# A change to a kernel

A Trainium2 kernel in raw Bass. Each change is traced through the code before it is run; then its result is given, and at the end why.

## The inputs

From the reference program:

~~~python
kernel_name = 'mk_adj_resnorm_d1_adj_r2_1f7e69'
_drawn_inputs = setup_inputs
def setup_inputs(seed: int=0):
    np.random.seed(seed)
    _w = jnp.asarray
    def _rec_inputs():
        import jax
        import jax.numpy as jnp
        _gk = jax.random.key(seed)
        x = -0.0001071 + 1.001 * jax.random.normal(jax.random.fold_in(_gk, 1), (8, 1500, 64), jnp.float32)
        _w = (1.0 + jnp.arange(1500, dtype=jnp.float32)) ** (-0.5)
        _w = _w / _w.mean()
        _pij = jnp.clip(0.0106667 * _w[:, None] * _w[None, :], 0.0, 1.0)
        _a = jax.random.uniform(jax.random.fold_in(_gk, 2), (8, 1500, 1500)) < _pij
        _af = _a.astype(jnp.float32)
        adj = _af
        return (x, adj)
    x, adj = _rec_inputs()
    def _L0_gnn_setup():
        import jax, jax.numpy as jnp
        import numpy as np
        B, N, F = (2, 1500, 64)
        H, OUT, ATT = (4, 16, 16)
        DENSITY = 0.01
        key = jax.random.key(seed)
        ks = jax.random.split(key, 6)
        h = jax.random.normal(ks[0], (B, N, F), dtype=jnp.float32)
        a = (jax.random.uniform(ks[1], (B, N, N)) < DENSITY).astype(jnp.float32)
        glorot = lambda k, shape: jax.random.uniform(k, shape, jnp.float32, -1.0, 1.0) * jnp.sqrt(6.0 / (shape[-2] + shape[-1]))
        kernel = glorot(ks[2], (H, F, OUT))
        attention_kernel = glorot(ks[3], (H, F, ATT))
        attention_kernel_2 = glorot(ks[4], (H, F, ATT))
        bias = jax.random.normal(ks[5], (1, 1, H, OUT), dtype=jnp.float32) * 0.01
        return {'h': h, 'a': a, 'kernel': kernel, 'attention_kernel': attention_kernel, 'attention_kernel_2': attention_kernel_2, 'bias': bias}
    _L0_gnn_all = _L0_gnn_setup()
    _L0_gnn_in = {k: v for k, v in _L0_gnn_all.items() if k in ('kernel', 'attention_kernel', 'attention_kernel_2', 'bias')}
    del _L0_gnn_all
    return {'x': x, 'adj': adj, 'L0_gnn_kernel': _L0_gnn_in['kernel'], 'L0_gnn_attention_kernel': _L0_gnn_in['attention_kernel'], 'L0_gnn_attention_kernel_2': _L0_gnn_in['attention_kernel_2'], 'L0_gnn_bias': _L0_gnn_in['bias']}
def setup_inputs(seed=0):
    import zlib
    import numpy as np
    out = dict(_drawn_inputs(seed))
    spreads = {}
    factors = {'L0_gnn_bias': 7.56}
    for name, (base, spread) in spreads.items():
        noise = np.random.default_rng([zlib.crc32(name.encode()), seed]).standard_normal(out[name].shape)
        drawn = base * np.exp(spread * noise) if base else spread * noise
        out[name] = jnp.asarray(drawn.astype(out[name].dtype))
    for name, factor in factors.items():
        out[name] = (out[name] * factor).astype(out[name].dtype)
    return out
~~~

## The kernel

This version passes the check below. Parts that the changes do not touch are left out, as marked.

~~~python
from contextlib import ExitStack
import concourse.bass as bass
from concourse import mybir
F32 = mybir.dt.float32
BF16 = mybir.dt.bfloat16
I32 = mybir.dt.int32
ALU = mybir.AluOpType
ACT = mybir.ActivationFunctionType
AX_X = mybir.AxisListType.X
P = 128
B, N, F, H, D = 8, 1500, 64, 4, 16
T = 125
NT = N // T
SJ = 4
W = SJ * T
NS = NT // SJ
NPAD = 1536
UNITS = H * NT
UB = NS * UNITS
BANKS = 6
PROBS = 4
LOWS = 3
LEAKS = 3
VALUES_LAG = 12
KINDS = "adeadaed"
LIFT_LAG = 2
RELU_LEAD = 2
ADD_LAG = 0
COMBINE_LAG = 4
HF = H * D
OW = 32
BIG = 2.0 ** 100
GAIN = 4.0
LOW = 0.05
HIGH = 0.25
EPS = 1e-5
SELF_PART = (0, 0, 1, 1, 0, 2)
OTHER_PART = (0, 1, 0, 1, 2, 0)
KR = D * len(SELF_PART)
SAFE = 60.0
ROOT_STEPS = 3
ROOT = 3 + 3 * ROOT_STEPS
NEWTON = NS + ROOT - 1
SPLITS = 6 * NS
MAXIMA = NT * H
PARTS = 7
CONSTS = 10
STACK_DMAS = 2 * len(SELF_PART)
XT_ROUNDS = 2
PROJ_ROUNDS = XT_ROUNDS + NS
VALS_ROUNDS = PROJ_ROUNDS + 2
PREP_ROUNDS = VALS_ROUNDS + 3
ROUNDS = PREP_ROUNDS + NS
PREP_AT = [36, 40, 44, 48, 52, 56, 60, 84, 88, 92]
TAKE_LAG = -1
OUT_AT = 16
FINISH_AT = (7, 17, 19, 21, 23, 25, 27, 29, 39)
CENTER_AT = 30
ROOT_AT = 63
SCALE_AT = 64
_USES = [n for _, n in sorted([(u, n) for n, u in enumerate(PREP_AT)] + [(UNITS * k + OUT_AT, -1 - k) for k in range(NS)])]
PREP_PLACE = [1 + _USES.index(k) for k in range(PREP_ROUNDS)]
OUT_PLACE = [1 + _USES.index(-1 - k) for k in range(NS)]
OUT_PLACE_LAST = [1, 2, 3]
def kind(u):
    return KINDS[u % len(KINDS)]
def nth(kinds, u):
    return sum(kind(v) in kinds for v in range(u + 1))
DS = [u for u in range(UB) if kind(u) == "d"]
A_UNITS, D_UNITS, E_UNITS = (nth(k, UB - 1) for k in "ade")
def gat_layer(nc, x, adj, w_feat, w_self, w_other, bias, out):
    with ExitStack() as ctx:
        def sb(name, shape, dt):
            return ctx.enter_context(nc.sbuf_tensor(name, shape, dt))
        def sem(name):
            return ctx.enter_context(nc.semaphore(name))
        w_proj = sb("w_proj", [F, 2 * HF], F32)
        w_val = sb("w_val", [F, HF], F32)
        bias_rep = sb("bias_rep", [P, HF], F32)
        ident = sb("ident", [P, P], F32)
        head_sum = sb("head_sum", [P, 2 * H], F32)
        x_sb = [sb(f"x_sb{p}", [P, NT, F], F32) for p in range(2)]
        xT = sb("xT", [F, N], F32)
        proj = sb("proj", [P, N], F32)
        rest = sb("rest", [P, N], F32)
        parts = [sb(f"part{k}", [P, N], BF16) for k in range(3)]
        self_st = [sb(f"self_st{p}", [KR + 3, H, N], BF16) for p in range(2)]
        other_st = [sb(f"other_st{p}", [KR, H, NPAD], BF16) for p in range(2)]
        vals = [sb(f"vals{p}", [P, NT, H, OW], F32) for p in range(2)]
        edges = [sb(f"edges{k}", [P, SJ, NPAD], F32) for k in range(2)]
        edge_w = sb("edge_w", [P, T], BF16)
        probs = sb("probs", [P, PROBS, H, W], F32)
# ... lines 93 to 97 left out
        ob = sb("ob", [P, SJ, HF], F32)
        yb = sb("yb", [P, SJ, HF], F32)
        sq = sb("sq", [P, SJ, HF], F32)
        mean = sb("mean", [P, SJ], F32)
        cent = [sb(f"cent{p}", [P, NT, HF], F32) for p in range(2)]
        var = sb("var", [P, NT], F32)
        rstd = sb("rstd", [P, NT], F32)
        nwt = sb("nwt", [P, NT], F32)
        norm = sb("norm", [P, P], F32)
        norm_t = sb("norm_t", [P, P], F32)
        flag_f = sb("flag_f", [P, 4], F32)
        safe = [sb(f"safe{p}", [1, 1], I32) for p in range(2)]
        row_max = sb("row_max", [P, P], F32)
        row_tmp = sb("row_tmp", [P, P], F32)
        max_part = [sb(f"max_part{k}", [MAXIMA, T], BF16) for k in range(3)]
        shift_w = sb("shift_w", [KR + 3, P], BF16)
        parts_dram = nc.dram_tensor("parts_dram", (3, P, N), BF16).ap()
        z = ctx.enter_context(nc.psum_tensor("z", [P, 6, 512], F32))
        numer = ctx.enter_context(nc.psum_tensor("numer", [P, 512], F32))
        misc = ctx.enter_context(nc.psum_tensor("misc", [P, 512], F32))
        weights_in = sem("weights_in")
        x_in = sem("x_in")
        edges_in = [sem(f"edges_in{k}") for k in range(2)]
        consts = sem("consts")
        misc_full = sem("misc_full")
        misc_free = sem("misc_free")
        splits = sem("splits")
        stacks_in = sem("stacks_in")
# ... lines 126 to 144 left out
        pads = sem("pads")
        ident_ready = sem("ident_ready")
        vals_init = sem("vals_init")
        edges_init = [sem(f"edges_init{k}") for k in range(2)]
        parts_out = sem("parts_out")
        flag = sem("flag")
        safe_ready = sem("safe_ready")
# ... lines 152 to 161 left out
        def at(b, per, n):
            return b * per + n
        def edges_count(b, par, st):
            return (b - par) * (16 * NS // 2) + 16 * ((par * NS + st) // 2 + 1)
        def use(b, n):
            return b * ROUNDS + (PREP_ROUNDS - 1 + n)
        def batches(eng, batch):
            batch(0, 0, first=True)
            with eng.Fori(0, B // 2 - 1) as i:
                batch(2 * i + 1, 1)
                batch(2 * i + 2, 0)
            batch(B - 1, 1, last=True)
        @block.sync
        def _(sp):
            def load_x(b, buf):
                sp.dma_start(x_sb[buf][0:T, :, :],
                             x[b, :, :].rearrange("(j p) f -> p j f", p=T)).then_inc(x_in, 16)
            def load_edges(b, par, st):
                sp.dma_start(edges[(par * NS + st) % 2][0:T, :, 0:N],
                             adj[b, st * W:(st + 1) * W, :].rearrange("(j p) n -> p j n", p=T)
                             ).then_inc(edges_in[(par * NS + st) % 2], 16)
            def stack(buf, k, done, written):
                sp.wait_ge(splits, done + (NS, 3 * NS, 6 * NS)[k])
                sp.dma_start(parts_dram[k, :, :], parts[k][:, :]).then_inc(parts_out, 16)
                sp.wait_ge(parts_out, written + 16 * (k + 1))
                for g in range(len(SELF_PART)):
                    rows = slice(g * D, (g + 1) * D)
                    if SELF_PART[g] == k:
                        sp.dma_start(self_st[buf][rows, :, :],
                                     parts_dram[k, 0:HF, :].rearrange("(h d) n -> d h n", h=H)).then_inc(stacks_in, 16)
                    if OTHER_PART[g] == k:
                        sp.dma_start(other_st[buf][rows, :, 0:N],
                                     parts_dram[k, HF:2 * HF, :].rearrange("(h d) n -> d h n", h=H)
                                     ).then_inc(stacks_in, 16)
# ... lines 196 to 204 left out
            sp.dma_start(bias_rep[:, :],
                         bias.rearrange("a b h d -> (a b) (h d)").broadcast_to([P, HF])).then_inc(weights_in, 16)
            sp.wait_ge(edges_init[0], 1)
            load_edges(0, 0, 0)
            for k in range(3):
                stack(0, k, 0, 0)
            def large_scores(b, par):
                with sp.Fori(0, NT) as t:
                    sp.wait_ge(big_read, at(b, MAXIMA, 1) + t * H)
                    sp.dma_start(rest[0:T, :], adj[b, bass.ts(t, T), :]).then_inc(big_adj_in, 16)
                sp.wait_ge(big_parts, at(b, PARTS, PARTS))
                for k in range(3):
                    sp.dma_start(self_st[par][KR + k:KR + k + 1, :, :].rearrange("p h (j n) -> p (h j) n", n=T),
                                 max_part[k][:, :]).then_inc(shift_in, 16)
            def store(b, par):
                sp.wait_ge(normed, at(b, 1, 2))
                sp.dma_start(out[b, :, :].rearrange("(j p) f -> p j f", p=T),
                             cent[par][0:T, :, :]).then_inc(stored[par], 16)
            def batch(b, par, first=False, last=False):
                sp.wait_ge(safe_ready, at(b, 1, 1))
                sp.sem_inc(gate, 1)
                small = sp.value_load(safe[par][0:1, 0:1], min_val=0, max_val=1)
                with sp.If(small == 0):
                    large_scores(b, par)
                with sp.Else():
                    sp.sem_inc(big_adj_in, 16 * NT)
                    sp.sem_inc(shift_in, 16 * 3)
                for st in range(NS):
                    if first and st == 0:
                        sp.wait_ge(edges_init[1], 1)
                    if not (last and st == NS - 1):
                        sp.wait_ge(expd, at(b, UB, st * UNITS + BANKS))
                        if st == NS - 1:
                            load_edges(b + 1, 1 - par, 0)
                        else:
                            load_edges(b, par, st + 1)
                    if st == 0 and not last:
                        sp.wait_ge(resid, at(b, NS, 1))
                        load_x(b + 1, 1 - par)
                        stack(1 - par, 0, at(b, SPLITS, SPLITS), at(b, 48, 48))
                    if st == 1 and not last:
                        stack(1 - par, 1, at(b, SPLITS, SPLITS), at(b, 48, 48))
                if not last:
                    stack(1 - par, 2, at(b, SPLITS, SPLITS), at(b, 48, 48))
                if not first:
                    store(b - 1, 1 - par)
                if last:
                    store(b, par)
# ... lines 253 to 255 left out
        @block.gpsimd
        def _(pool):
            pool.sem_inc(normed, 1)
            pool.memset(ident[:, :], 0.0).then_inc(consts, 1)
            pool.memset(head_sum[:, :], 1.0).then_inc(consts, 1)
            pool.wait_ge(consts, 2)
            pool.affine_select(out=ident[:, :], in_=ident[:, :], compare_op=ALU.not_equal, fill=1.0, base=0,
                               pattern=[[-1, P]], channel_multiplier=1).then_inc(ident_ready, 1)
            pool.affine_select(out=head_sum[:, :], in_=head_sum[:, :], compare_op=ALU.is_ge, fill=0.0, base=0,
                               pattern=[[-D, 2 * H]], channel_multiplier=1).then_inc(consts, 1)
            pool.memset(edge_w[:, :], 0.0).then_inc(consts, 1)
            pool.wait_ge(consts, 4)
            pool.affine_select(out=head_sum[:, :], in_=head_sum[:, :], compare_op=ALU.is_ge, fill=0.0, base=D - 1,
                               pattern=[[D, 2 * H]], channel_multiplier=-1).then_inc(consts, 1)
            pool.affine_select(out=edge_w[:, :], in_=edge_w[:, :], compare_op=ALU.not_equal, fill=BIG, base=0,
                               pattern=[[-1, T]], channel_multiplier=1).then_inc(consts, 1)
            pool.wait_ge(consts, 6)
            pool.affine_select(out=edge_w[:, :], in_=edge_w[:, :], compare_op=ALU.not_equal, fill=-BIG, base=-T,
                               pattern=[[0, T]], channel_multiplier=1).then_inc(consts, 1)
            for p in range(2):
                pool.memset(other_st[p][:, :, N:NPAD], 0.0).then_inc(consts, 1)
            for m in (norm, norm_t, row_max, row_tmp):
                pool.memset(m[:, :], 0.0).then_inc(pads, 1)
            pool.memset(shift_w[:, :], 1.0).then_inc(consts, 1)
            pool.memset(edges[1][:, :, :], 1.0).then_inc(edges_init[1], 1)
            def split(k, n):
                cols = slice((k % NS) * W, (k % NS + 1) * W)
                step = k // NS
                if k >= NS:
                    pool.wait_ge(splits, n + k - NS + 1)
                if step in (0, 2, 5):
                    src, dst = ((proj, parts[0]), None, (rest, parts[1]), None, None, (rest, parts[2]))[step]
                    pool.sem_inc(gate, 1)
                    pool.tensor_scalar(dst[:, cols], src[:, cols], 1.0, 0.0, ALU.mult, ALU.add).then_inc(splits, 1)
                elif step == 1:
                    pool.tensor_tensor(rest[:, cols], proj[:, cols], parts[0][:, cols],
                                       ALU.subtract).then_inc(splits, 1)
                elif step == 3:
                    pool.tensor_tensor(rest[:, cols], rest[:, cols], parts[1][:, cols],
                                       ALU.subtract).then_inc(splits, 1)
                else:
                    pool.tensor_tensor(proj[:, cols], proj[:, cols], proj[:, cols], ALU.mult).then_inc(splits, 1)
            def center(b, par, st):
                buf = par if st >= 0 else 1 - par
                rows = cent[buf][0:T, st % NS * SJ:(st % NS + 1) * SJ, :]
                pool.wait_ge(mean_ready, at(b, NS, st + 1))
                if st == 0:
                    pool.wait_ge(stored[par], (b - par) * 8 + 16)
                pool.tensor_tensor(rows, yb[0:T, :, :], mean[0:T, :].unsqueeze(2).broadcast_to([T, SJ, HF]),
                                   ALU.subtract).then_inc(centered, 1)
                pool.wait_ge(centered, at(b, NS, st + 1))
                pool.tensor_tensor(sq[0:T, :, :], rows, rows, ALU.mult).then_inc(squared, 1)
            def scale_rows(b, par):
                pool.wait_ge(rstd_ready, at(b, 1, 1))
                pool.tensor_tensor(cent[par][0:T, :, :], cent[par][0:T, :, :],
                                   rstd[0:T, :].unsqueeze(2).broadcast_to([T, NT, HF]), ALU.mult).then_inc(normed, 1)
            def batch(b, par, first=False, last=False):
                if not first:
                    center(b, par, -1)
                if not last:
                    pool.wait_ge(parts_out, at(b, 48, 48))
                    for k in range(SPLITS):
                        if k < NS:
                            pool.wait_ge(misc_free, use(b, PREP_PLACE[XT_ROUNDS + k]) + 1)
                        split(k, at(b, SPLITS, SPLITS))
                center(b, par, 0)
                if not first:
                    scale_rows(b - 1, 1 - par)
                center(b, par, 1)
# ... lines 325 to 328 left out
        def _(pe):
            def xT_round(buf, r, n):
                pe.wait_ge(misc_free, n)
                for k in range(3):
                    j = 6 * r + 2 * k
                    m = nc.tensor.transpose(misc[:, k * T:(k + 1) * T],
                                            x_sb[buf][0:T, j:j + 2, :].rearrange("p j f -> p (j f)"),
                                            ident[0:T, 0:T])
                m.then_inc(misc_full, 1)
            def proj_round(r, n):
                pe.wait_ge(misc_free, n)
                nc.tensor.matmul(misc[:, 0:W], w_proj[:, :], xT[:, r * W:(r + 1) * W],
                                 start=True, stop=True).then_inc(misc_full, 1)
            def vals_round(r, n):
                pe.wait_ge(misc_free, n)
                for c in range(8 * r, min(8 * r + 8, NT)):
                    m = nc.tensor.matmul(misc[0:T, (c - 8 * r) * HF:(c - 8 * r + 1) * HF], xT[:, c * T:(c + 1) * T],
                                         w_val[:, :], start=True, stop=True)
                m.then_inc(misc_full, 1)
            def norms_round(r, n, split_done):
                pe.wait_ge(misc_free, n)
                if r == 0:
                    pe.wait_ge(splits, split_done - NS)
                    for c in range(NT):
                        m = nc.tensor.matmul(misc[0:T, c * 2 * H:(c + 1) * 2 * H], proj[:, c * T:(c + 1) * T],
                                             head_sum[:, :], start=True, stop=True)
                else:
                    m = nc.tensor.transpose(misc[:, 0:P], (norm if r == 1 else norm_t)[:, :], ident[:, :])
                m.then_inc(misc_full, 1)
            def prep_round(buf, r, n, split_done):
                if r < XT_ROUNDS:
                    xT_round(buf, r, n)
                elif r < PROJ_ROUNDS:
                    proj_round(r - XT_ROUNDS, n)
                elif r < VALS_ROUNDS:
                    vals_round(r - PROJ_ROUNDS, n)
                else:
                    norms_round(r - VALS_ROUNDS, n, split_done)
            def out_round(n):
                pe.wait_ge(misc_free, n)
                for j in range(SJ):
                    m = nc.tensor.transpose(misc[0:T, j * P:(j + 1) * P], o_sb[:, j * T:(j + 1) * T], ident[:, :])
                m.then_inc(misc_full, 1)
            pe.wait_ge(ident_ready, 1)
            pe.wait_ge(x_in, 16)
            for r in range(PREP_ROUNDS):
                if r == XT_ROUNDS:
                    pe.wait_ge(weights_in, 64)
                    pe.wait_ge(consts, CONSTS)
                    pe.wait_ge(vals_init, 4)
                prep_round(0, r, r + 1, SPLITS)
            def masks(u, par, start):
                st, c = u // UNITS, (u // H) % NT
                for j in range(SJ):
                    tile = edges[(par * NS + st) % 2][0:T + 1, j, c * T:c * T + P].bitcast(BF16)
                    m = nc.tensor.matmul(z[:, u % BANKS, j * T:(j + 1) * T],
                                         tile.rearrange("p (n two) -> p n two", two=2)[:, :, 1],
                                         edge_w[0:T + 1, :], start=start and j == 0, stop=not start,
                                         skip_group_check=True)
                return m
            def scores(u, par, start, stop):
                st, c, h = u // UNITS, (u // H) % NT, u % H
                return nc.tensor.matmul(z[:, u % BANKS, 0:W], other_st[par][0:KR, h, c * T:c * T + P],
                                        self_st[par][0:KR, h, st * W:(st + 1) * W], start=start, stop=stop,
                                        skip_group_check=True)
            def unit(u, b, par, large):
                if u % UNITS == 0:
                    pe.wait_ge(edges_in[(par * NS + u // UNITS) % 2], edges_count(b, par, u // UNITS))
                if not large and u >= BANKS and kind(u - BANKS) == "d":
                    pe.wait_ge(leaky_dve, at(b, D_UNITS, nth("d", u - BANKS)))
                else:
                    pe.wait_ge(expd, at(b, UB, u + 1))
                if kind(u) == "a" or large and kind(u) == "e":
                    scores(u, par, True, False).then_inc(scored, 1)
                else:
                    masks(u, par, True)
                    scores(u, par, False, True).then_inc(scored, 1)
            def lift(u, b, par, large):
                st, h = u // UNITS, u % H
# ... lines 408 to 416 left out
                if large:
                    m = nc.tensor.matmul(z[:, u % BANKS, 0:W], shift_w[KR:KR + 3, :],
                                         self_st[par][KR:KR + 3, h, st * W:(st + 1) * W],
                                         start=False, stop=True, skip_group_check=True)
                m.then_inc(lifted if kind(u) == "a" else lifted_large, 1)
            def values(t, b, par):
                pe.wait_ge(expd, at(b, UB, H * (t + 1) + BANKS))
                pe.wait_ge(combined, at(b, E_UNITS, nth("e", H * t + H - 1) + LOWS))
                if t % NT == 0:
                    pe.wait_ge(numer_free, at(b, NS, t // NT + 1))
                for h in range(H):
                    m = nc.tensor.matmul(numer[h * OW:(h + 1) * OW, 0:W], vals[par][0:T, t % NT, h, :],
                                         probs[0:T, t % PROBS, h, :], start=t % NT == 0, stop=t % NT == NT - 1,
                                         skip_group_check=True)
                m.then_inc(pv_done, 1)
            def large_scores(b, par):
                pe.wait_ge(expd, at(b, UB, BANKS))
                pe.sem_inc(gate, 1)
                with pe.Fori(0, NT) as t:
                    for h in range(H):
                        pe.wait_ge(big_read, at(b, MAXIMA, h) + t * H)
                        for k in range(NS):
                            m = nc.tensor.matmul(z[0:T, 3 * (h % 2) + k, 0:W],
                                                 self_st[par][0:KR, h, bass.ts(t, T)],
                                                 other_st[par][0:KR, h, k * W:(k + 1) * W], start=True, stop=True,
                                                 skip_group_check=True)
                        m.then_inc(big_scored, 1)
                pe.wait_ge(big_parts, at(b, PARTS, 3))
                nc.tensor.transpose(z[:, 0, 0:P], row_max[:, :], ident[:, :]).then_inc(big_turned, 1)
                pe.wait_ge(big_parts, at(b, PARTS, PARTS))
            def units(b, par, first, last, large):
# ... lines 448 to 469 left out
            def batch(b, par, first=False, last=False):
                pe.wait_ge(stacks_in, at(b, 16 * STACK_DMAS, 16 * STACK_DMAS))
                pe.wait_ge(safe_ready, at(b, 1, 1))
                pe.sem_inc(gate, 1)
                small = pe.value_load(safe[par][0:1, 0:1], min_val=0, max_val=1)
                with pe.If(small == 0):
                    large_scores(b, par)
                    pe.wait_ge(shift_in, at(b, 48, 48))
                    units(b, par, first, last, large=True)
                with pe.Else():
                    pe.sem_inc(big_scored, MAXIMA)
                    pe.sem_inc(big_turned, 1)
                    pe.sem_inc(relu_large, E_UNITS)
                    units(b, par, first, last, large=False)
# ... lines 484 to 489 left out
        def _(act):
            act.sem_inc(expd, BANKS)
            def relu(u, b):
                bank = z[0:T, u % BANKS, 0:W]
                act.wait_ge(scored, at(b, UB, u + 1))
                nc.scalar.activation(bank, bank, ACT.Relu, scale=GAIN
                                     ).then_inc(leaky_act if kind(u) == "a" else relu_large, 1)
            def units(b, large):
                for v in range(UB + RELU_LEAD):
# ... lines 499 to 523 left out
            def batch(b, par, first=False, last=False):
                act.wait_ge(safe_ready, at(b, 1, 1))
                act.sem_inc(gate, 1)
                small = act.value_load(safe[par][0:1, 0:1], min_val=0, max_val=1)
                with act.If(small == 0):
                    units(b, large=True)
                with act.Else():
                    act.sem_inc(lifted_large, D_UNITS + E_UNITS)
                    units(b, large=False)
            batches(act, batch)
        @block.vector
        def _(dve):
            dve.sem_inc(resid, 1)
            dve.sem_inc(big_read, 1)
            dve.sem_inc(misc_free, 1)
            dve.sem_inc(numer_free, 1)
            dve.sem_inc(pv_done, PROBS)
            dve.sem_inc(combined, LOWS)
            def split(k):
                cols = slice((k % NS) * W, (k % NS + 1) * W)
                step = k // NS
                if k >= NS:
                    dve.wait_ge(splits, k - NS + 1)
                if step in (0, 2, 5):
                    src, dst = ((proj, parts[0]), None, (rest, parts[1]), None, None, (rest, parts[2]))[step]
                    if step == 0:
                        dve.wait_ge(misc_free, XT_ROUNDS + k + 2)
                    nc.vector.tensor_copy(dst[:, cols], src[:, cols]).then_inc(splits, 1)
                elif step == 1:
                    nc.vector.tensor_tensor(rest[:, cols], proj[:, cols], parts[0][:, cols],
                                            ALU.subtract).then_inc(splits, 1)
                elif step == 3:
                    nc.vector.tensor_tensor(rest[:, cols], rest[:, cols], parts[1][:, cols],
                                            ALU.subtract).then_inc(splits, 1)
                else:
                    nc.vector.tensor_tensor(proj[:, cols], proj[:, cols], proj[:, cols], ALU.mult).then_inc(splits, 1)
            def take(buf, r, n, flags):
                dve.wait_ge(misc_full, n)
                if r < XT_ROUNDS:
                    for k in range(2):
                        m = nc.vector.tensor_copy(
                            xT[:, 6 * T * r:6 * T * (r + 1)].rearrange("f (j k n) -> f j k n", k=2, n=T)[:, :, k, :],
                            misc[k * F:(k + 1) * F, 0:3 * T].rearrange("f (j n) -> f j n", n=T))
                    m.then_inc(misc_free, 1)
                elif r < PROJ_ROUNDS:
                    s0 = (r - XT_ROUNDS) * W
                    nc.vector.tensor_copy(proj[:, s0:s0 + W], misc[:, 0:W]).then_inc(misc_free, 1)
                elif r < VALS_ROUNDS:
                    c0 = 8 * (r - PROJ_ROUNDS)
                    c1 = min(c0 + 8, NT)
                    nc.vector.tensor_copy(vals[buf][0:T, c0:c1, :, 0:D],
                                          misc[0:T, 0:(c1 - c0) * HF].rearrange("p (c h d) -> p c h d", c=c1 - c0, h=H)
                                          ).then_inc(misc_free, 1)
                elif r == VALS_ROUNDS:
                    nc.vector.reduce_max(norm[0:T, 0:2 * H],
                                         misc[0:T, 0:NT * 2 * H].rearrange("p (c k) -> p k c", k=2 * H),
                                         axis=AX_X).then_inc(misc_free, 1)
                elif r == VALS_ROUNDS + 1:
                    nc.vector.reduce_max(norm_t[0:2 * H, 0:1], misc[0:2 * H, 0:P], axis=AX_X).then_inc(misc_free, 1)
                else:
                    nc.vector.reduce_max(flag_f[0:1, 0:1], misc[0:1, 0:H], axis=AX_X).then_inc(flag, 1)
                    nc.vector.reduce_max(flag_f[0:1, 1:2], misc[0:1, H:2 * H], axis=AX_X).then_inc(misc_free, 1)
                    dve.wait_ge(misc_free, n + 1)
                    dve.wait_ge(flag, flags + 1)
                    nc.vector.tensor_tensor(flag_f[0:1, 2:3], flag_f[0:1, 0:1], flag_f[0:1, 1:2],
                                            ALU.mult).then_inc(flag, 1)
                    dve.wait_ge(flag, flags + 2)
                    nc.vector.tensor_scalar(flag_f[0:1, 3:4], flag_f[0:1, 2:3], 1.0 / 16, SAFE * SAFE,
                                            ALU.mult, ALU.is_le).then_inc(flag, 1)
                    dve.wait_ge(flag, flags + 3)
                    nc.vector.tensor_copy(safe[buf][0:1, 0:1], flag_f[0:1, 3:4]).then_inc(safe_ready, 1)
            def large_scores(b):
                with dve.Fori(0, NT) as t:
                    dve.wait_ge(big_adj_in, at(b, 16 * NT, 16) + t * 16)
                    nc.vector.tensor_scalar(rest[0:T, :], rest[0:T, :], -1.0, BIG,
                                            ALU.add, ALU.mult).then_inc(big_max, 1)
                    for h in range(H):
                        dve.wait_ge(big_max, at(b, MAXIMA + NT, h + 1) + t * (H + 1))
                        dve.wait_ge(big_scored, at(b, MAXIMA, h + 1) + t * H)
                        nc.vector.tensor_tensor(proj[0:T, :].rearrange("p (k n) -> p k n", k=NS),
                                                z[0:T, 3 * (h % 2):3 * (h % 2) + 3, 0:W],
                                                rest[0:T, :].rearrange("p (k n) -> p k n", k=NS),
                                                ALU.add).then_inc(big_read, 1)
                        dve.wait_ge(big_read, at(b, MAXIMA, h + 2) + t * H)
                        nc.vector.reduce_max(row_max[0:T, bass.ds(h * NT + t, 1)], proj[0:T, :],
                                             axis=AX_X).then_inc(big_max, 1)
                mx, tmp = row_max[0:T, 0:MAXIMA], row_tmp[0:T, 0:MAXIMA]
                dve.wait_ge(big_max, at(b, MAXIMA + NT, MAXIMA + NT))
                nc.vector.tensor_scalar(tmp, mx, -BIG / 1024, None, ALU.is_gt).then_inc(big_parts, 1)
                dve.wait_ge(big_parts, at(b, PARTS, 1))
                nc.vector.scalar_tensor_tensor(tmp, mx, -1.0, tmp, ALU.mult, ALU.mult).then_inc(big_parts, 1)
                dve.wait_ge(big_parts, at(b, PARTS, 2))
                nc.vector.scalar_tensor_tensor(mx, tmp, 1.0 + GAIN, tmp, ALU.mult, ALU.min).then_inc(big_parts, 1)
                dve.wait_ge(big_turned, at(b, 1, 1))
                turned, left = z[0:MAXIMA, 0, 0:T], row_tmp[0:MAXIMA, 0:T]
                nc.vector.tensor_copy(max_part[0][:, :], turned).then_inc(big_parts, 1)
                dve.wait_ge(big_parts, at(b, PARTS, 4))
                nc.vector.tensor_tensor(left, turned, max_part[0][:, :], ALU.subtract).then_inc(big_parts, 1)
                dve.wait_ge(big_parts, at(b, PARTS, 5))
                nc.vector.tensor_copy(max_part[1][:, :], left).then_inc(big_parts, 1)
                dve.wait_ge(big_parts, at(b, PARTS, 6))
                nc.vector.tensor_tensor(max_part[2][:, :], left, max_part[1][:, :],
                                        ALU.subtract).then_inc(big_parts, 1)
            def relu(u, b, first):
                bank, n = z[0:T, u % BANKS, 0:W], nth("d", u)
                dve.wait_ge(scored, at(b, UB, u + 1))
                if n > LEAKS:
                    dve.wait_ge(expd, at(b, UB, BANKS + 1 + DS[n - LEAKS - 1]))
                elif not first:
                    dve.wait_ge(expd, at(b, UB, BANKS + 1 - UB + DS[n - LEAKS - 1]))
                nc.vector.tensor_scalar(leak[0:T, n % LEAKS, :], bank, 0.0, GAIN,
                                        ALU.max, ALU.mult).then_inc(half, 1)
            def add(u, b, large):
                bank, n = z[0:T, u % BANKS, 0:W], nth("d", u)
                dve.wait_ge(half, at(b, D_UNITS, n))
                nc.vector.tensor_tensor(bank if large else leak[0:T, n % LEAKS, :], bank, leak[0:T, n % LEAKS, :],
                                        ALU.add).then_inc(leaky_dve, 1)
            def combine(u, b):
                n = nth("e", u)
                prob = probs[0:T, (u // H) % PROBS, u % H, :]
                dve.wait_ge(expd, at(b, UB, BANKS + u + 1))
                nc.vector.tensor_tensor(prob, prob, low[0:T, (n - 1) % LOWS, :], ALU.max).then_inc(combined, 1)
            def finish(step, st, b, par, misc_n):
                buf, t0 = par if st >= 0 else 1 - par, st % NS * SJ
                summed = misc[0:T, 0:SJ * P].rearrange("p (j c) -> p j c", c=OW)
                if step == 0:
                    dve.wait_ge(pv_done, at(b, NS * NT, (st + 1) * NT + PROBS))
                    nc.vector.tensor_copy(o_sb[:, :], numer[:, 0:W]).then_inc(numer_free, 1)
                elif step == 1:
                    dve.wait_ge(misc_full, misc_n)
                    nc.vector.tensor_scalar(den[0:T, :], summed[:, :, D], 1e-30, None, ALU.max).then_inc(epi, 1)
                elif step == 2:
                    dve.wait_ge(epi, at(b, 4 * NS, 4 * st + 1))
                    nc.vector.reciprocal(rden[0:T, :], den[0:T, :]).then_inc(epi, 1)
                elif step == 3:
                    dve.wait_ge(epi, at(b, 4 * NS, 4 * st + 2))
                    nc.vector.tensor_tensor(ob[0:T, :, :].rearrange("p j (h d) -> p (j h) d", d=D),
                                            summed[:, :, 0:D],
                                            rden[0:T, :].unsqueeze(2).broadcast_to([T, SJ * H, D]),
                                            ALU.mult).then_inc(misc_free, 1)
                elif step == 4:
                    dve.wait_ge(misc_free, misc_n + 1)
                    nc.vector.tensor_tensor(ob[0:T, :, :], ob[0:T, :, :],
                                            bias_rep[0:T, :].unsqueeze(1).broadcast_to([T, SJ, HF]),
                                            ALU.add).then_inc(epi, 1)
                elif step == 5:
                    dve.wait_ge(epi, at(b, 4 * NS, 4 * st + 3))
                    nc.vector.scalar_tensor_tensor(yb[0:T, :, :], ob[0:T, :, :], 0.0,
                                                   x_sb[buf][0:T, t0:t0 + SJ, :], ALU.max,
                                                   ALU.add).then_inc(resid, 1)
                elif step == 6:
                    dve.wait_ge(resid, at(b, NS, st + 2))
                    nc.vector.reduce_sum(mean[0:T, :], yb[0:T, :, :], axis=AX_X).then_inc(epi, 1)
                elif step == 7:
                    dve.wait_ge(epi, at(b, 4 * NS, 4 * st + 4))
                    nc.vector.tensor_scalar(mean[0:T, :], mean[0:T, :], 1.0 / HF, None,
                                            ALU.mult).then_inc(mean_ready, 1)
                elif step == 8:
                    dve.wait_ge(squared, at(b, NS, st + 1))
                    nc.vector.reduce_sum(var[0:T, t0:t0 + SJ], sq[0:T, :, :],
                                         axis=AX_X).then_inc(newton, 1)
            def inverse_root(step, b):
                v, y, t = var[0:T, :], rstd[0:T, :], nwt[0:T, :]
                dve.wait_ge(newton, at(b, NEWTON, NS + step))
                if step == 0:
                    nc.vector.tensor_scalar(v, v, 1.0 / HF, EPS, ALU.mult, ALU.add).then_inc(newton, 1)
                elif step == 1:
                    nc.vector.tensor_scalar(t.bitcast(I32), v.bitcast(I32), 1, None,
                                            ALU.logical_shift_right).then_inc(newton, 1)
                elif step == 2:
                    dve.wait_ge(normed, at(b, 1, 1))
                    nc.vector.tensor_scalar(y.bitcast(I32), t.bitcast(I32), -1.0, float(0x5F3759DF),
                                            ALU.mult, ALU.add).then_inc(newton, 1)
                elif step % 3 == 0:
                    nc.vector.tensor_tensor(t, y, y, ALU.mult).then_inc(newton, 1)
                elif step % 3 == 1:
                    nc.vector.scalar_tensor_tensor(t, t, -0.5, v, ALU.mult, ALU.mult).then_inc(newton, 1)
                else:
                    nc.vector.scalar_tensor_tensor(y, t, 1.5, y, ALU.add, ALU.mult
                                                   ).then_inc(rstd_ready if step == ROOT - 1 else newton, 1)
            nc.vector.memset(edges[0][:, :, :], 1.0).then_inc(edges_init[0], 1)
            for p in range(2):
                nc.vector.memset(vals[p][:, :, :, :], 0.0).then_inc(vals_init, 1)
            dve.wait_ge(vals_init, 2)
            for p in range(2):
                nc.vector.memset(vals[p][:, :, :, D:D + 1], 1.0).then_inc(vals_init, 1)
            dve.wait_ge(pads, 4)
            for r in range(PREP_ROUNDS):
                if r == VALS_ROUNDS:
                    for k in range(SPLITS):
                        split(k)
                take(0, r, r + 1, 0)
            def batch(b, par, first=False, last=False):
                dve.wait_ge(safe_ready, at(b, 1, 1))
                dve.sem_inc(gate, 1)
                small = dve.value_load(safe[par][0:1, 0:1], min_val=0, max_val=1)
                with dve.If(small == 0):
                    large_scores(b)
                    units(b, par, first, last, large=True)
                with dve.Else():
                    dve.sem_inc(big_read, MAXIMA)
                    dve.sem_inc(big_max, MAXIMA + NT)
                    dve.sem_inc(big_parts, PARTS)
                    units(b, par, first, last, large=False)
# ... lines 728 to 754 left out
_INS = ["x", "adj", "L0_gnn_kernel", "L0_gnn_attention_kernel", "L0_gnn_attention_kernel_2", "L0_gnn_bias"]
def kernel(**inputs):
# ... lines 757 to 762 left out
    for name in _INS:
        a = _np.ascontiguousarray(inputs[name])
        arrays[f"in_{name}"] = a
        args.append(nc.dram_tensor(f"in_{name}", a.shape, _mybir.dt.from_np(a.dtype), kind="ExternalInput").ap())
    out = nc.dram_tensor("out", (B, N, F), F32, kind="ExternalOutput").ap()
# ... lines 768 to 771 left out
~~~

## The check

Each version is built for the chip and then run in the instruction-level simulator with its race detector on. The run must end, and the outputs must be finite and agree with the reference within bounds. A version can fail by a data race, a semaphore race, a deadlock, NaN or inf, wrong values, a read of memory that it has not written, or a refusal by the build. The simulator fills memory that was never written with NaN and refuses most reads of bytes that still belong to an earlier tile.

## Change 1, to the kernel above

~~~diff
--- before.py
+++ after.py
@@ -49,9 +49,9 @@
 XT_ROUNDS = 2
 PROJ_ROUNDS = XT_ROUNDS + NS
 VALS_ROUNDS = PROJ_ROUNDS + 2
-PREP_ROUNDS = VALS_ROUNDS + 3
+PREP_ROUNDS = VALS_ROUNDS + 2
 ROUNDS = PREP_ROUNDS + NS
-PREP_AT = [36, 40, 44, 48, 52, 56, 60, 84, 88, 92]
+PREP_AT = [36, 40, 44, 48, 52, 56, 60, 84, 88]
 TAKE_LAG = -1
 OUT_AT = 16
 FINISH_AT = (7, 17, 19, 21, 23, 25, 27, 29, 39)
@@ -78,7 +78,7 @@
         w_val = sb("w_val", [F, HF], F32)
         bias_rep = sb("bias_rep", [P, HF], F32)
         ident = sb("ident", [P, P], F32)
-        head_sum = sb("head_sum", [P, 2 * H], F32)
+        head_sum = sb("head_sum", [P, OW], F32)
         x_sb = [sb(f"x_sb{p}", [P, NT, F], F32) for p in range(2)]
         xT = sb("xT", [F, N], F32)
         proj = sb("proj", [P, N], F32)
@@ -104,8 +104,7 @@
         rstd = sb("rstd", [P, NT], F32)
         nwt = sb("nwt", [P, NT], F32)
         norm = sb("norm", [P, P], F32)
-        norm_t = sb("norm_t", [P, P], F32)
-        flag_f = sb("flag_f", [P, 4], F32)
+        flag_f = sb("flag_f", [P, 2 * H + 4], F32)
         safe = [sb(f"safe{p}", [1, 1], I32) for p in range(2)]
         row_max = sb("row_max", [P, P], F32)
         row_tmp = sb("row_tmp", [P, P], F32)
@@ -181,7 +180,7 @@
                              adj[b, st * W:(st + 1) * W, :].rearrange("(j p) n -> p j n", p=T)
                              ).then_inc(edges_in[(par * NS + st) % 2], 16)
             def stack(buf, k, done, written):
-                sp.wait_ge(splits, done + (NS, 3 * NS, 6 * NS)[k])
+                sp.wait_ge(splits, done + (NS, 4 * NS, 6 * NS)[k])
                 sp.dma_start(parts_dram[k, :, :], parts[k][:, :]).then_inc(parts_out, 16)
                 sp.wait_ge(parts_out, written + 16 * (k + 1))
                 for g in range(len(SELF_PART)):
@@ -262,11 +261,11 @@
             pool.affine_select(out=ident[:, :], in_=ident[:, :], compare_op=ALU.not_equal, fill=1.0, base=0,
                                pattern=[[-1, P]], channel_multiplier=1).then_inc(ident_ready, 1)
             pool.affine_select(out=head_sum[:, :], in_=head_sum[:, :], compare_op=ALU.is_ge, fill=0.0, base=0,
-                               pattern=[[-D, 2 * H]], channel_multiplier=1).then_inc(consts, 1)
+                               pattern=[[-D, OW]], channel_multiplier=1).then_inc(consts, 1)
             pool.memset(edge_w[:, :], 0.0).then_inc(consts, 1)
             pool.wait_ge(consts, 4)
             pool.affine_select(out=head_sum[:, :], in_=head_sum[:, :], compare_op=ALU.is_ge, fill=0.0, base=D - 1,
-                               pattern=[[D, 2 * H]], channel_multiplier=-1).then_inc(consts, 1)
+                               pattern=[[D, OW]], channel_multiplier=-1).then_inc(consts, 1)
             pool.affine_select(out=edge_w[:, :], in_=edge_w[:, :], compare_op=ALU.not_equal, fill=BIG, base=0,
                                pattern=[[-1, T]], channel_multiplier=1).then_inc(consts, 1)
             pool.wait_ge(consts, 6)
@@ -274,23 +273,27 @@
                                pattern=[[0, T]], channel_multiplier=1).then_inc(consts, 1)
             for p in range(2):
                 pool.memset(other_st[p][:, :, N:NPAD], 0.0).then_inc(consts, 1)
-            for m in (norm, norm_t, row_max, row_tmp):
+            for m in (norm, row_max, row_tmp):
                 pool.memset(m[:, :], 0.0).then_inc(pads, 1)
             pool.memset(shift_w[:, :], 1.0).then_inc(consts, 1)
-            pool.memset(edges[1][:, :, :], 1.0).then_inc(edges_init[1], 1)
+            for p in range(2):
+                pool.memset(vals[p][:, :, :, :], 0.0).then_inc(vals_init, 1)
+                pool.memset(edges[p][:, :, :], 1.0).then_inc(edges_init[p], 1)
+                pool.wait_ge(vals_init, 2 * p + 1)
+                pool.memset(vals[p][:, :, :, D:D + 1], 1.0).then_inc(vals_init, 1)
             def split(k, n):
                 cols = slice((k % NS) * W, (k % NS + 1) * W)
                 step = k // NS
                 if k >= NS:
                     pool.wait_ge(splits, n + k - NS + 1)
-                if step in (0, 2, 5):
-                    src, dst = ((proj, parts[0]), None, (rest, parts[1]), None, None, (rest, parts[2]))[step]
+                if step in (0, 3, 5):
+                    src, dst = ((proj, parts[0]), None, None, (rest, parts[1]), None, (rest, parts[2]))[step]
                     pool.sem_inc(gate, 1)
                     pool.tensor_scalar(dst[:, cols], src[:, cols], 1.0, 0.0, ALU.mult, ALU.add).then_inc(splits, 1)
                 elif step == 1:
                     pool.tensor_tensor(rest[:, cols], proj[:, cols], parts[0][:, cols],
                                        ALU.subtract).then_inc(splits, 1)
-                elif step == 3:
+                elif step == 4:
                     pool.tensor_tensor(rest[:, cols], rest[:, cols], parts[1][:, cols],
                                        ALU.subtract).then_inc(splits, 1)
                 else:
@@ -348,12 +351,13 @@
             def norms_round(r, n, split_done):
                 pe.wait_ge(misc_free, n)
                 if r == 0:
-                    pe.wait_ge(splits, split_done - NS)
-                    for c in range(NT):
-                        m = nc.tensor.matmul(misc[0:T, c * 2 * H:(c + 1) * 2 * H], proj[:, c * T:(c + 1) * T],
-                                             head_sum[:, :], start=True, stop=True)
-                else:
-                    m = nc.tensor.transpose(misc[:, 0:P], (norm if r == 1 else norm_t)[:, :], ident[:, :])
+                    pe.wait_ge(splits, split_done - 3 * NS)
+                    for k in range(NS):
+                        m = nc.tensor.matmul(misc[k * OW:(k + 1) * OW, 0:W], head_sum[:, :],
+                                             proj[:, k * W:(k + 1) * W], start=True, stop=True,
+                                             skip_group_check=True)
+                else:
+                    m = nc.tensor.transpose(misc[:, 0:P], norm[:, :], ident[:, :])
                 m.then_inc(misc_full, 1)
             def prep_round(buf, r, n, split_done):
                 if r < XT_ROUNDS:
@@ -374,8 +378,8 @@
             for r in range(PREP_ROUNDS):
                 if r == XT_ROUNDS:
                     pe.wait_ge(weights_in, 64)
+                if r == VALS_ROUNDS:
                     pe.wait_ge(consts, CONSTS)
-                    pe.wait_ge(vals_init, 4)
                 prep_round(0, r, r + 1, SPLITS)
             def masks(u, par, start):
                 st, c = u // UNITS, (u // H) % NT
@@ -544,15 +548,15 @@
                 step = k // NS
                 if k >= NS:
                     dve.wait_ge(splits, k - NS + 1)
-                if step in (0, 2, 5):
-                    src, dst = ((proj, parts[0]), None, (rest, parts[1]), None, None, (rest, parts[2]))[step]
+                if step in (0, 3, 5):
+                    src, dst = ((proj, parts[0]), None, None, (rest, parts[1]), None, (rest, parts[2]))[step]
                     if step == 0:
                         dve.wait_ge(misc_free, XT_ROUNDS + k + 2)
                     nc.vector.tensor_copy(dst[:, cols], src[:, cols]).then_inc(splits, 1)
                 elif step == 1:
                     nc.vector.tensor_tensor(rest[:, cols], proj[:, cols], parts[0][:, cols],
                                             ALU.subtract).then_inc(splits, 1)
-                elif step == 3:
+                elif step == 4:
                     nc.vector.tensor_tensor(rest[:, cols], rest[:, cols], parts[1][:, cols],
                                             ALU.subtract).then_inc(splits, 1)
                 else:
@@ -575,23 +579,23 @@
                                           misc[0:T, 0:(c1 - c0) * HF].rearrange("p (c h d) -> p c h d", c=c1 - c0, h=H)
                                           ).then_inc(misc_free, 1)
                 elif r == VALS_ROUNDS:
-                    nc.vector.reduce_max(norm[0:T, 0:2 * H],
-                                         misc[0:T, 0:NT * 2 * H].rearrange("p (c k) -> p k c", k=2 * H),
+                    nc.vector.reduce_max(norm[0:NS * OW, 0:1], misc[0:NS * OW, 0:W], axis=AX_X).then_inc(misc_free, 1)
+                else:
+                    nc.vector.reduce_max(flag_f[0:1, 0:2 * H],
+                                         misc[0:1, 0:NS * OW].rearrange("p (k c) -> p c k", c=OW)[:, 0:2 * H, :],
                                          axis=AX_X).then_inc(misc_free, 1)
-                elif r == VALS_ROUNDS + 1:
-                    nc.vector.reduce_max(norm_t[0:2 * H, 0:1], misc[0:2 * H, 0:P], axis=AX_X).then_inc(misc_free, 1)
-                else:
-                    nc.vector.reduce_max(flag_f[0:1, 0:1], misc[0:1, 0:H], axis=AX_X).then_inc(flag, 1)
-                    nc.vector.reduce_max(flag_f[0:1, 1:2], misc[0:1, H:2 * H], axis=AX_X).then_inc(misc_free, 1)
                     dve.wait_ge(misc_free, n + 1)
+                    nc.vector.reduce_max(flag_f[0:1, 2 * H:2 * H + 2],
+                                         flag_f[0:1, 0:2 * H].rearrange("p (k h) -> p k h", h=H),
+                                         axis=AX_X).then_inc(flag, 1)
                     dve.wait_ge(flag, flags + 1)
-                    nc.vector.tensor_tensor(flag_f[0:1, 2:3], flag_f[0:1, 0:1], flag_f[0:1, 1:2],
-                                            ALU.mult).then_inc(flag, 1)
+                    nc.vector.tensor_tensor(flag_f[0:1, 2 * H + 2:2 * H + 3], flag_f[0:1, 2 * H:2 * H + 1],
+                                            flag_f[0:1, 2 * H + 1:2 * H + 2], ALU.mult).then_inc(flag, 1)
                     dve.wait_ge(flag, flags + 2)
-                    nc.vector.tensor_scalar(flag_f[0:1, 3:4], flag_f[0:1, 2:3], 1.0 / 16, SAFE * SAFE,
+                    nc.vector.tensor_scalar(flag_f[0:1, 2 * H + 3:2 * H + 4], flag_f[0:1, 2 * H + 2:2 * H + 3], 1.0 / 16, SAFE * SAFE,
                                             ALU.mult, ALU.is_le).then_inc(flag, 1)
                     dve.wait_ge(flag, flags + 3)
-                    nc.vector.tensor_copy(safe[buf][0:1, 0:1], flag_f[0:1, 3:4]).then_inc(safe_ready, 1)
+                    nc.vector.tensor_copy(safe[buf][0:1, 0:1], flag_f[0:1, 2 * H + 3:2 * H + 4]).then_inc(safe_ready, 1)
             def large_scores(b):
                 with dve.Fori(0, NT) as t:
                     dve.wait_ge(big_adj_in, at(b, 16 * NT, 16) + t * 16)
@@ -655,7 +659,7 @@
                 elif step == 2:
                     dve.wait_ge(epi, at(b, 4 * NS, 4 * st + 1))
                     nc.vector.reciprocal(rden[0:T, :], den[0:T, :]).then_inc(epi, 1)
-                elif step == 3:
+                elif step == 4:
                     dve.wait_ge(epi, at(b, 4 * NS, 4 * st + 2))
                     nc.vector.tensor_tensor(ob[0:T, :, :].rearrange("p j (h d) -> p (j h) d", d=D),
                                             summed[:, :, 0:D],
@@ -701,16 +705,15 @@
                 else:
                     nc.vector.scalar_tensor_tensor(y, t, 1.5, y, ALU.add, ALU.mult
                                                    ).then_inc(rstd_ready if step == ROOT - 1 else newton, 1)
-            nc.vector.memset(edges[0][:, :, :], 1.0).then_inc(edges_init[0], 1)
-            for p in range(2):
-                nc.vector.memset(vals[p][:, :, :, :], 0.0).then_inc(vals_init, 1)
-            dve.wait_ge(vals_init, 2)
-            for p in range(2):
-                nc.vector.memset(vals[p][:, :, :, D:D + 1], 1.0).then_inc(vals_init, 1)
-            dve.wait_ge(pads, 4)
             for r in range(PREP_ROUNDS):
+                if r == PROJ_ROUNDS:
+                    dve.wait_ge(vals_init, 4)
+                    for k in range(3 * NS):
+                        split(k)
                 if r == VALS_ROUNDS:
-                    for k in range(SPLITS):
+                    dve.wait_ge(pads, 3)
+                if r == VALS_ROUNDS + 1:
+                    for k in range(3 * NS, SPLITS):
                         split(k)
                 take(0, r, r + 1, 0)
             def batch(b, par, first=False, last=False):
~~~

### Trace

1. The diff, hunk by hunk.
 - Constants: `PREP_ROUNDS` 10 → 9, `PREP_AT` loses 92.
 - Tiles: `head_sum` [P,8] → [P,32]; `norm_t` removed; `flag_f` 4 → 12 columns.
 - `stack`: part 1 waits for `4 * NS` on `splits`, not `3 * NS`.
 - Pool: `head_sum` patterns widened; three `pads` memsets; `vals` and both `edges` memsets now on Pool.
 - Pool and DVE `split`: the square moves to step 2, part 1 to step 3, the second subtract to step 4.
 - PE `norms_round`: `head_sum` becomes stationary, output in `misc[k*32:(k+1)*32, 0:W]`; one transpose instead of two.
 - PE prologue: the `consts` wait moves to `VALS_ROUNDS`, the `vals_init` wait goes.
 - DVE `take`: new reductions into `norm` and `flag_f`.
 - DVE `finish`: `elif step == 3:` becomes `elif step == 4:`.
 - DVE prologue: memsets removed; splits issued in two groups.

2. Constants. NS = 12 // 4 = 3, XT_ROUNDS 2, PROJ_ROUNDS 5, VALS_ROUNDS 7, PREP_ROUNDS 9, ROUNDS 12. `PREP_AT` has nine entries, rounds 0 to 8, so `PREP_PLACE` and `_USES` stay consistent. `use(b, n)` starts at 12b + 8 + n. The prologue makes nine takes and DVE pre-increments `misc_free` by 1, giving 10 = use(0,1) + 1. Consistent.

3. Can the reordered split read something too early? Group s of three waits for `splits` to reach k - NS + 1, so the group before it on the same columns is finished. Step 1 reads `proj` before step 2 squares it; step 3 copies `rest` to `parts[1]`; step 4 subtracts it; step 5 writes `parts[2]`. Part 1 is complete at 12 = 4 * NS, which `stack` now awaits. The squares are complete at 9, and `norms_round` waits for `split_done - 3 * NS` = 18 - 9 = 9. The orders match.

4. Could the prologue lock up between DVE and PE? After takes 0 to 4, `misc_free` is 6. Split k = 2 waits for XT_ROUNDS + 2 + 2 = 6, met. Splits 0 to 8 are issued before take 5, which brings `splits` to 9 without needing PE. PE round 7 needs `misc_free` 8 and `splits` 9, both reachable. Take 7 then runs, splits 9 to 17 follow, and take 8 waits for PE's transpose, which needs only `misc_free` 9. No cycle there.

5. Pool init. For p = 0: `vals_init` 1, edges 0, wait for 1, ones → 2. For p = 1: memset → 3, wait for 3, ones → 4. At each wait the issued increments total exactly the awaited value, so all must have landed, including the zeros under the ones. DVE waits for 4 before the `vals` takes. The removed PE wait is covered: `vals` reaches PE only after DVE's take, through `misc_free`. SP waits for `edges_init[0]` before loading edges 0 and for `edges_init[1]` in the first batch; both are incremented once on Pool.

6. `consts`: ident, head_sum, head_sum select, edge_w, head_sum select, edge_w select, edge_w select, two `other_st`, `shift_w` make 10 = CONSTS. PE first uses `head_sum` in round 7, after the moved wait; transposes before that use `ident`, behind `ident_ready`, and `w_proj` stays behind `weights_in`. For column i ≥ 8 the first select needs p ≥ 16i ≥ 128, so columns 8 to 31 are zero.

7. Is the new matmul legal? The stationary operand is [128, 32], the moving [128, 500], and outputs start at partitions 0, 32 and 64, filling one quadrant each. The Trainium skill's PSUM page says `first_mm` clears the bank's `has_written` bits, not its data, and only over the quadrants written, so the three do not disturb one another, and none accumulates. 500 fp32 is 2000 bytes, within one bank.

8. `norm[0:96, 0:1]` takes the maxima; the rest of `norm` is zero from the `pads` memsets (now 3, awaited as 3). After the transpose, row 0 holds 128 values; the view (k c) → c k takes c = 0..7 over k = 0..2 into `flag_f[0:1, 0:8]`. DVE waits `misc_free` n + 1 before reading it, then pairs of four heads reduce into columns 8 and 9, the product goes to 10, the comparison to 11. `flag` still rises three times per round: waits flags+1, +2, +3 match. `norm_t` has no remaining printed use. Tile growth is under 200 bytes and `norm_t` frees 512.

9. `finish`. Is there still a branch for every step? The chain now reads `elif step == 2`, then `elif step == 4` with the `rden` multiply and `.then_inc(misc_free, 1)`, then a second `elif step == 4` with the bias add and `.then_inc(epi, 1)`, then `elif step == 5`. Python takes the first match. Step 3 matches nothing and issues nothing; step 4 issues the multiply; the bias add is never issued.

10. Does PE starve on `misc_free`? The multiply still happens once per stage, at position 23 instead of 21, before the next prep at 36. The count is kept, so not from this.

11. `epi` by number for b = 0, st = 0. Step 1 increments to 1. Step 2 waits for 1, increments to 2. Step 4 (multiply) waits for 2 and does not touch `epi`. Step 5: `dve.wait_ge(epi, at(b, 4 * NS, 4 * st + 3))` waits for 3. The printed increments of `epi` are in steps 1, 2, the dead bias branch and step 6. Step 6 stands behind step 5 on the same in-order DVE stream, and its wait on `resid` needs step 5 too. So `epi` stays at 2.

12. Can some unseen increment supply the third? The DVE `units` body that calls `finish`, and some Act and PE lines, are left out. The waits 4st + 1, + 2, + 3, + 4 are sized for a base of zero and four increments per stage, one after each of steps 1, 2, 4 and 6; a hidden spare would make these waits pass early. On the printed lines none exists.

13. What follows: DVE stops in batch 0, stage 0. `mean_ready` never rises, so Pool's `center(0, 0, 0)` waits; `resid` stays at 1. SP's first `resid` wait accepts 1, but its `store` waits for `normed`. ACT and PE stop when DVE's leaky-relu units and combines cease. Nothing times itself free.

14. Weighing. The prologue and norm rewrite close on their semaphores. The missing bias add would also give wrong values, but no output comes out for it to be seen in. The stop on `epi` is met on every schedule and comes first. Forecast: the first batch hangs at step 5 of `finish`, a deadlock.

Verdict before the run: it deadlocks (chance of passing: 2 in 100).

### Result

The version deadlocked.

~~~text
DeadlockException: Deadlock detected!
simulate(): machine quiescent with 43 timeline(s) still parked — deadlock:
  core 0 I-146: parked on SemWait { wait: SyncWait { sync_type: semaphore, id: 117, ant_name: Some("expd"), wait_mode: sem_ge_imm, wait_value: Some(102), wait_reg: None }, receive_overhead_ns: 0 }
  core 0 I-15092: parked on SemWait { wait: SyncWait { sync_type: semaphore, id: 112, ant_name: Some("leaky_dve"), wait_mode: sem_ge_imm, wait_value: Some(29), wait_reg: None }, receive_overhead_ns: 4 }
  core 0 I-21233: parked on SemWait { wait: SyncWait { sync_type: semaphore, id: 122, ant_name: Some("epi"), wait_mode: sem_ge_imm, wait_value: Some(3), wait_reg: None }, receive_overhead_ns: 7 }
  core 0 I-3137: parked on SemWait { wait: SyncWait { sync_type: semaphore, id: 116, ant_name: Some("combined"), wait_mode: sem_ge_imm, wait_value: Some(21), wait_reg: None }, receive_overhead_ns: 29 }
[cut]
~~~

## Trying a fix

Steps 9 and 11 found this fault. The message parks I-21233 on `epi` with wait value 3, the wait of `finish` step 5. The duplicated `elif step == 4:` hides the bias add and its increment; the multiply must return to `step == 3`.

~~~diff
--- before.py
+++ after.py
@@ -660,5 +660,5 @@
                     dve.wait_ge(epi, at(b, 4 * NS, 4 * st + 1))
                     nc.vector.reciprocal(rden[0:T, :], den[0:T, :]).then_inc(epi, 1)
-                elif step == 4:
+                elif step == 3:
                     dve.wait_ge(epi, at(b, 4 * NS, 4 * st + 2))
                     nc.vector.tensor_tensor(ob[0:T, :, :].rearrange("p j (h d) -> p (j h) d", d=D),
~~~

With the multiply at step 3, step 4 reaches the bias add, which supplies the third `epi` increment, so steps 5 to 8 can proceed and the bias enters the output. The patch adds no count or space. The risk is a fault in the new norm rounds or the reordered splits that the deadlock hid; their printed waits close, with `proj` last read by the squares and the norm matmuls. A pass is likely. Chance of passing: 91 in 100.

The patched version passed the check.

The pass confirms that the `epi` wait is met and that the outputs, with the bias add built again, agree with the reference; no chip ran the patched version. The patch cures the fault. Against the failed version it builds the bias branch again, with that branch's wait on `misc_free` and its one `epi` increment per stage, so "adds no count" holds only against the kernel before the change. It adds no wait that the kernel before the change lacked, and it gives up no intended part of the change. The norm rounds and reordered splits passed together with it, and no run tested any of those hunks alone.

## Why change 1 failed

The rule comes from the code: a wait needs increments that add up to its value, and only branches that are reached emit theirs. Before the change each `finish` step matched a branch of its own, so the bias add was built. A chip would hang too, since the increment is missing from the program; the Trainium skill's page on hangs lists unsatisfiable waits as a cause.

The trace in hindsight. The forecast was right, and by the real cause, found in steps 9 and 11.

Step 13 is loose on the sync engine: "but its `store` waits for `normed`". The engine likely stops before `store`, since a wait on `expd` at 102 is parked and the printed stage 2 wait, st * UNITS + BANKS, gives 102.

Step 12 rested on the left-out `units` lines; the parked `epi` wait settles that no spare increment came. Step 10's positions for the multiply also rest on those lines. Its "before the next prep at 36" is false for stage 0: `_USES` puts the output rounds at 16, 64 and 112 of a batch, and the next entry of `PREP_AT` after 64 is 84. The count of `misc_free` is kept all the same.

To carry over. When a change edits a condition in an `elif` chain of numbered steps, check that each step still matches exactly one branch. Then recount the semaphore increments of any branch that has become unreachable against the later waits.
